# A change to a kernel

A Trainium2 kernel in raw Bass for eight cores. Each change is traced through the code before it is run; then its result is given, and at the end why.

## The inputs

From the reference program:

~~~python
kernel_name = 'mk_recurrent_d2_jaxref_1024_1cded3'
~~~

The reference program's inputs, by name, type and shape, before any split over the cores:

~~~text
L0_attn_x: float32 [8, 2048, 1024]
L0_attn_Wq: float32 [16, 64, 1024]
L0_attn_bq: float32 [16, 64]
L0_attn_Wk: float32 [16, 64, 1024]
L0_attn_bk: float32 [16, 64]
L0_attn_Wv: float32 [16, 64, 1024]
L0_attn_bv: float32 [16, 64]
L0_ffn_w_gate: float32 [2816, 1024]
L0_ffn_w_up: float32 [2816, 1024]
L0_ffn_w_down: float32 [1024, 2816]
L1_attn_norm_w: float32 [1024]
L1_attn_A_w: float32 [1024, 1024]
L1_attn_A_b: float32 [1024]
L1_attn_B_w: float32 [1024, 1024]
L1_attn_C_w: float32 [1024, 1024]
L1_attn_D_w: float32 [1024, 1024]
L1_attn_out_w: float32 [1024, 1024]
L1_attn_out_b: float32 [1024]
L1_ffn_norm_weight: float32 [1024]
L1_ffn_gate_w: float32 [8, 1024]
L1_ffn_w1: float32 [8, 2048, 1024]
L1_ffn_b1: float32 [8, 2048]
L1_ffn_w2: float32 [8, 1024, 2048]
L1_ffn_b2: float32 [8, 1024]
~~~

## The kernel

This version passes the check below. Parts that the changes do not touch are left out, as marked.

~~~python
import itertools
import numpy as np
import ml_dtypes
import concourse.bass as bass
import concourse.mybir as mybir
from concourse.bass_types import AP
from concourse.bass_utils import run_bass_kernel_spmd
F32 = mybir.dt.float32
BF16 = mybir.dt.bfloat16
I32 = mybir.dt.int32
I16 = mybir.dt.int16
AF = mybir.ActivationFunctionType
ALU = mybir.AluOpType
AX = mybir.AxisListType
B, S, D = 8, 2048, 1024
NT = S // 128
ND = D // 128
# ... lines 18 to 23 left out
KB = 1024
# ... lines 25 to 54 left out
def run_block(nc, sems, narrative):
    with nc.Block() as block:
        @block.sync
        def _(e):
            narrative(Prog("sync", e, sems))
        @block.gpsimd
        def _(e):
            narrative(Prog("gpsimd", e, sems))
        @block.tensor
        def _(e):
            narrative(Prog("tensor", e, sems))
        @block.vector
        def _(e):
            narrative(Prog("vector", e, sems))
        @block.scalar
        def _(e):
# ... lines 71 to 73 left out
SEM_NAMES = ["sx0", "sx1", "sw0", "sw1", "sw2", "sw3", "gw0", "gw1", "gw2",
             "gw3", "gpd", "sac", "sb2", "ted", "ved", "sed", "std0", "std1",
             "stx0", "stx1", "pod", "scs", "zfs", "lxc", "bvs", "xls", "sls",
             "wdl", "tls", "zls", "zst", "tst", "tris", "obrs"]
SEM_GROUPS = {"rings": 8, "wfs": 4, "ows": 2, "xts": 8, "xrs": 3, "b2s": 2, "oss": 2, "gas": 4,
              "fin": 4, "wqs": 10, "lxs": 5, "lxg": 4, "wls": 3, "wss": 2, "sos": 2, "wgs": 6,
              "x1l": 2, "x1w": 2}
SEM_NAMES += [f"{g}{i}" for g, n in SEM_GROUPS.items() for i in range(n)]
class _NSWrap:
# ... lines 83 to 85 left out
    def alloc_sbuf_tensor(self, name, shape, dtype, **kw):
        return self._nc.alloc_sbuf_tensor(self._pfx + name, shape, dtype, **kw)
# ... lines 88 to 100 left out
def done_by(inst, ctr, n=1):
    inst.then_inc(ctr.h, n)
    return (ctr, ctr.bump(n))
def after(eng, *tokens):
    for t in tokens:
        if t is not None:
            eng.wait_ge(t[0].h, t[1])
def make_consts(nc):
# ... lines 109 to 142 left out
    for n in ("rstd", "c0", "a1", "c1", "a2", "c2", "rq", "m1", "m2", "mx", "wt1", "wt2"):
# ... lines 144 to 150 left out
    const("ps2", [128, NT], I32)
    const("cnt", [128, 1], F32)
    const("cry", [128, 4], F32)
    const("flag", [128, 1], I32)
    return cs, cur[0]
CAP = 640
# ... lines 157 to 163 stand in the diff
    x_h = dram["x1"]
    w_h = dram["wabcd_t"]
    o_h = dram["out"]
    xs_h = dram["xs"]
    os_h = dram["os"]
    w1_h = dram["w1T"]
# ... lines 170 to 174 left out
    mv, bst, rstd, c0, a1, c1, a2, c2, rq = (cs[n] for n in (
        "mv", "bs1", "rstd", "c0", "a1", "c1", "a2", "c2", "rq"))
    nn, sq, rr, lg, pw, mneg = (cs[n] for n in ("nn", "sq", "rr", "lg", "pw", "mneg"))
    m1, m2, mx, wt1, wt2, ps1, ps2, cnt, flag = (cs[n] for n in (
        "m1", "m2", "mx", "wt1", "wt2", "ps1", "ps2", "cnt", "flag"))
    W8 = NT * NE
    def place(name, shape, dtype, off):
        return nc.alloc_sbuf_tensor_at(pfx + name, shape, dtype, offset=off)
    zTa = big
    hTa = big + 32 * KB
    ra = big + 64 * KB
    qa = big + 128 * KB
    assert qa + 64 * KB <= SBUF_END, qa + 64 * KB
    zT = place("zT", [128, NT * D], BF16, zTa)
    hT = place("hT", [128, ND * S], BF16, hTa)
    tall = place("tall", [128, NT * D], BF16, big + 132 * KB)
    ta, oh1, oh2, rk = (place(n, [128, W8], F32, qa + 64 * KB + 512 * i)
                        for i, n in enumerate(("ta", "oh1", "oh2", "rk")))
    msk = place("msk", [128, W8], BF16, qa + 66 * KB)
    obr = place("obr", [1, D], BF16, qa + 62 * KB)
    ring = [place(f"ring{i}", [128, 4096], BF16, ra + 8 * KB * (3, 4, 5, 6, 7, 0, 1, 2)[i])
            for i in range(8)]
    hTe = place("hTe", [128, 16 * CAP], BF16, qa)
    b2b = [place(f"b2b{i}", [128, D], F32, qa + (20 + 4 * i) * KB) for i in range(2)]
    ost = [place(f"ost{i}", [128, D], F32, qa + (28 + 4 * i) * KB) for i in range(2)]
    xTe = [place(f"xTe{i}", [128, ND * CAP], BF16, qa + (46 - 10 * i) * KB)
           for i in range(2)]
    xrow = [place(f"xrow{i}", [128, D], BF16, qa + (56 + 2 * i) * KB) for i in range(3)]
    def gate_set(tag, goff, woff, foff):
        gs = {}
        for k, n in enumerate("abcd"):
            gs[n] = [place(f"g{n}{tag}{i}", [128, 512], F32,
                           goff + (4 * k + 2 * i) * KB) for i in range(2)]
        gs["wb"] = [place(f"wb{tag}{i}", [128, 4 * D], BF16, o) for i, o in enumerate(woff)]
        gs["wf"] = [place(f"wf{tag}{i}", [128, D], F32, o) for i, o in enumerate(foff)]
        return gs
# ... lines 211 to 220 stand in the diff
    xt2 = [place(f"xt2{i}", [128, D], F32, zTa + i * 4 * KB) for i in range(4)]
    ot = [place(f"ot{i}", [128, D], F32, zTa + (16 + i * 4) * KB) for i in range(4)]
    owT = [place(f"owT{i}", [128, ND * D // 2], BF16, qa + (36 + 18 * i) * KB)
           for i in range(2)]
    def b3(t, n, w):
        b = t[:]
        return AP(b.tensor, b.offset, [list(b.ap[0]), [1, n], [0, w]])
    def r3(t):
        return t[:].rearrange("p (t e) -> p t e", e=NE)
    def rc3(k):
        b = rcs[:]
        return AP(b.tensor, b.offset + k * NE, [list(b.ap[0]), [0, NT], [1, NE]])
# ... lines 233 to 235 left out
    def start(p, bank, fb_free, bufs, k_nw2, k_id, k_pw):
        V, A, T, G, Y = p.ve, p.se, p.te, p.gp, p.sy
# ... lines 238 to 241 left out
        k_tri = done_by(G.dma_start(out=tri[:], in_=dram["tri"].ap()), p.tris, 16)
# ... lines 243 to 245 left out
        k_gw = done_by(V.tensor_tensor(
            gws[:].rearrange("p (j e) -> p j e", e=NE),
            gwf[:].rearrange("p (j e) -> p j e", e=NE), b3(nw2a, ND, NE),
            ALU.mult), p.ved)
# ... lines 250 to 256 left out
        def norm(t, x_, k_x1, k_x1f):
# ... lines 258 to 265 left out
            V.tensor_scalar(mneg[:, 0:1], mean, -1.0, None, ALU.mult)
            V.tensor_scalar(rr[:, 0:1], var, 1e-5, None, ALU.add)
# ... lines 268 to 270 left out
            V.tensor_tensor(sq[:, 1:2], var, sq[:, 0:1], ALU.mult)
            V.drain()
            V.tensor_scalar(rr[:, 1:2], sq[:, 1:2], 1e-5, None, ALU.add)
            V.tensor_scalar(rr[:, 2:3], sq[:, 1:2], 1e-6, None, ALU.add)
            k = done_by(V.tensor_scalar(rr[:, 3:4], sq[:, 1:2], 1e-5, None, ALU.add), p.ved)
            after(G, k, k_pw)
            k = done_by(G.tensor_tensor(nn[:], rr[:], pw[:], ALU.pow), p.pod)
            yield
            after(A, k)
            def scaled(out, in_, by):
                return A.activation(out, in_, AF.Identity, scale=by)
            A.activation(rstd[:, col], nn[:, 0:1], AF.Identity, scale=1.0)
# ... lines 283 to 285 left out
            k = done_by(scaled(c0[:, col], mneg[:, 0:1], nn[:, 0:1]), p.sed)
            after(A, k)
            scaled(c1[:, col], c0[:, col], nn[:, 1:2])
            k = done_by(scaled(c2[:, col], c0[:, col], nn[:, 2:3]), p.sed)
            after(A, k, k_ztr.get(t - 1))
            k_z = done_by(A.activation(zb[:], x_[:], AF.Identity, bias=c1[:, col],
                                       scale=a1[:, col]), p.sed)
            after(A, k_t.get(t - 1))
            k_x1f[t] = done_by(A.activation(xr[:], x_[:], AF.Identity, bias=c2[:, col],
                                            scale=a2[:, col]), p.sed)
            after(G, k_x1f[t], k_tst.get(t - 1), k_nw2 if t == 0 else None)
            k_t[t] = done_by(G.tensor_tensor(tb[:], xr[:], nw2b[:], ALU.mult), p.pod)
# ... lines 298 to 300 left out
            yield
# ... lines 302 to 313 left out
            yield
# ... lines 315 to 322 left out
            fb_free[b] = k_lg[t] = done_by(V.tensor_scalar(
                lg[:, t * NE:(t + 1) * NE], pq[b][:, 0:NE], rq[:, col], None, ALU.mult),
                p.ved)
            yield
        ab_tok = {}
# ... lines 328 to 331 left out
        def load_abcd(nk, w, gs, *room):
            i = wf_n.get(id(gs), 0)
            wf_n[id(gs)] = i + 1
            sl = i % len(gs["wf"])
            after(Y, wf_free.get((id(gs), sl)), *room)
            k_wf[nk, w] = sl, done_by(Y.dma_start(out=gs["wf"][sl][:], in_=w_h.ap()[nk, w]),
                                      p.wfs[sl], 16)
        def cast_abcd(nk, w, gs, *room):
            wb = gs["wb"][nk % len(gs["wb"])]
            sl, k = k_wf[nk, w]
            after(V, k, ab_free.get(nk - len(gs["wb"])), *room)
            wf_free[id(gs), sl] = ab_tok[nk, w] = done_by(V.tensor_tensor(
                wb[:, w * D:(w + 1) * D].rearrange("p (j n) -> p j n", j=ND),
                gs["wf"][sl][:].rearrange("p (j n) -> p j n", j=ND), b3(nwa, ND, 128),
                ALU.mult), p.ved)
        k_bank = {}
# ... lines 348 to 353 stand in the diff
            after(Y, k_zst[4 * c + 3], k_zst[4 * c + 2], *room)
# ... lines 355 to 366 stand in the diff
                    inst = T.matmul(bank[:], wb[:, w * D + j * 128: w * D + (j + 1) * 128],
                                    strided_ap(zT, ch * 4 * D + j * 128,
# ... lines 369 to 386 stand in the diff
                    else:
                        inst = A.activation(g_[:], bank[:], AF.Sigmoid)
# ... lines 389 to 395 stand in the diff
                    V.drain()
                    if nk < K0:
                        V.tensor_copy(cry[:, nk:nk + 1], carry[nk])
# ... lines 399 to 408 stand in the diff
        def load_piece():
            k = piece_next[0]
            if k >= 8 * NE:
                return
            piece_next[0] += 1
            e, i = k // 8, k % 8
            if k >= 8:
                after(G, piece_free[k - 8])
# ... lines 417 to 425 left out
                    [:, 4 * q:4 * q + 4, :]
            piece_tok[k] = done_by(G.dma_start(out=d_, in_=s_), sem, 16)
        l1 = L1()
        l1.norm = norm
        l1.k_bank = k_bank
        l1.load_z = load_z
# ... lines 432 to 439 stand in the diff
            after(Y, k_dn, k_lg[last], k_t[last], k_zst[last], k_zst[last - 1],
                  k_xst[last], k_xst[last - 1])
            for c in range(4):
                after(Y, k_tst[4 * c + 3])
                k_tl[c] = done_by(Y.dma_start(
                    out=tall[:, c * 4 * D:(c + 1) * 4 * D].rearrange("p (t d) -> p t d", t=4),
                    in_=dram["trow"].ap()[c * 512:(c + 1) * 512, :]
                    .rearrange("(t p) d -> p t d", p=128)), p.xts[4 + c], 16)
            after(G, k_dn)
            k_cast = done_by(G.dma_start(out=obr[:], in_=dram["outb_row"].ap()), p.obrs, 16)
            def top(src, one, best):
# ... lines 451 to 454 left out
                V.tensor_tensor(r3(rk), r3(rk), rc3(0), ALU.mult)
# ... lines 456 to 460 left out
            after(V, k_lg[last])
            top(lg, oh1, m1)
            V.scalar_tensor_tensor(ta[:], oh1[:], -1e30, lg[:], ALU.mult, ALU.add)
            V.drain()
            top(ta, oh2, m2)
            k_m = done_by(V.tensor_tensor(msk[:], oh1[:], oh2[:], ALU.add), p.ved)
# ... lines 467 to 475 stand in the diff
                                start=False, stop=(s == NT - 1))
            done_by(inst, p.ted)
            ctp = pq[6]
            for tc in range(NT):
                inst = T.matmul(ctp[:, 0:NE], ones[:], msk[:, tc * NE:(tc + 1) * NE],
                                start=(tc == 0), stop=(tc == NT - 1))
            k_rk = done_by(inst, p.ted)
            after(V, k_rk)
            V.tensor_scalar(ta[:], rkp[:, 0:W8], float(CAP), 1e6, ALU.is_ge, ALU.mult)
            V.tensor_tensor(r3(rk), rkp[:, 0:W8].rearrange("p (t e) -> p t e", e=NE),
                            rc3(1), ALU.add)
            V.tensor_reduce(cnt[:], ctp[:, 0:NE], axis=AX.X, op=ALU.max)
            V.drain()
            V.tensor_tensor(rk[:], rk[:], ta[:], ALU.add)
            V.tensor_scalar(flag[:], cnt[:], float(CAP), None, ALU.is_gt)
            V.drain()
            V.tensor_tensor(oh1[:], oh1[:], rk[:], ALU.mult)
            V.tensor_tensor(oh2[:], oh2[:], rk[:], ALU.mult)
            V.drain()
            V.tensor_reduce(m1[:], r3(oh1), axis=AX.X, op=ALU.add)
            V.tensor_reduce(m2[:], r3(oh2), axis=AX.X, op=ALU.add)
            V.drain()
            V.tensor_copy(ps1[:], m1[:])
            k_pos = done_by(V.tensor_copy(ps2[:], m2[:]), p.ved)
            last_slot = G.to_reg(SLOTS - 1)
            after(G, k_pos, k_fill)
            for tc in range(NT):
                after(G, k_tl[tc // 4])
                for ps in (ps1, ps2):
                    k_sc = done_by(G.indirect_dma_start(
# ... lines 506 to 513 stand in the diff
            V.tensor_scalar(wt1[:], wt2[:], 1.0, None, ALU.add)
            V.drain()
# ... lines 516 to 522 stand in the diff
            n_row = [0]
            blocks = [(e, blk) for e in range(NE) for blk in range(NBLK)]
            k_row = {}
            def load_rows():
                k = n_row[0]
                if k == len(blocks):
# ... lines 529 to 549 stand in the diff
            k_b2 = {}
            b2_free = {}
            def load_b2(e):
                after(Y, b2_free.get(e - 2), k_sc if e < 2 else None)
                k_b2[e] = done_by(Y.dma_start(
                    out=b2b[e % 2][:],
                    in_=b2_h.ap()[:, e * D:(e + 1) * D].partition_broadcast(128)),
# ... lines 557 to 566 stand in the diff
            k_mm2 = {}
            k_o = {}
            ost_n = [0]
            for e in range(NE):
                load_b2(e)
                if e == NE - 1:
                    k_room = xrow_free[(NE * NBLK - 1) % 3]
                    for w in (3, 1, 0, 2):
                        load_abcd(K0, w, g2nd, k_room)
                    for w in (3, 1, 0, 2):
                        cast_abcd(K0, w, g2nd, k_room)
                after(T, k_xT[e])
                for hc in range(16):
# ... lines 580 to 582 left out
                    after(T, k_bank.get(b), k_bank.get(b + 1))
# ... lines 584 to 591 left out
                    k_mm = done_by(inst, p.ted)
                    if hc % 4 == 3:
                        piece_free[e * 8 + hc // 4] = k_mm
                        load_piece()
                    after(A, k_mm, k_sc if e == 0 and hc == 0 else None)
                    k_bank[b] = k_bank[b + 1] = k_h[e] = done_by(A.activation(
                        hTe[:, hc * CAP:(hc + 1) * CAP].rearrange("p (n c) -> p n c", n=2),
                        two_banks(b), AF.Gelu, bias=b1s[:, e * 16 + hc: e * 16 + hc + 1]),
# ... lines 600 to 603 left out
                for blk in range(NBLK):
                    o_ = ost[ost_n[0] % 2]
                    k_o_free = k_o.get(ost_n[0] - 2)
                    for half in range(2):
                        b = 4 + (blk % 2) * 2 + half
                        after(T, k_mm2.get(b))
                        for hc in range(16):
                            inst = T.matmul(
                                pq[b][:],
                                hTe[:, hc * CAP + blk * 128: hc * CAP + (blk + 1) * 128],
                                ring[4 + hc // 4][:, (hc % 4) * D + half * 512:
                                                  (hc % 4) * D + (half + 1) * 512],
                                start=(hc == 0), stop=(hc == 15))
                        k_mm = done_by(inst, p.ted)
                        after(V, k_mm, k_b2[e])
                        if half == 0:
                            after(V, k_o_free, k_sc if e == 0 and blk == 0 else None)
                        k_mm2[b] = done_by(V.tensor_tensor(
                            o_[:, half * 512:(half + 1) * 512], pq[b][:],
                            b2b[e % 2][:, half * 512:(half + 1) * 512], ALU.add), p.ved)
                    s0 = e * CAP + blk * 128
                    after(Y, k_mm2[b])
# ... lines 626 to 628 left out
                    if e + 1 < NE:
                        turn_rows(e + 1, blk)
                        load_rows()
                b2_free[e] = k_mm2[b]
                for q in range(4):
                    piece_free[e * 8 + 4 + q] = k_mm
                for q in range(4):
                    load_piece()
# ... lines 637 to 687 stand in the diff
                k_ow[i] = done_by(G.dma_start(
# ... lines 689 to 700 stand in the diff
                if nk == ND - 2:
                    load_ow(0, ab_free[nk])
                    load_ow(1, ab_tok[ND - 1, 2])
            k_ab = ab_free[ND - 1]
            k_ps = {}
# ... lines 706 to 712 stand in the diff
                    k_x2[tc] = done_by(Y.dma_start(
                        out=xt2[tc % 4][:], in_=x_h.ap()[tc * 128:(tc + 1) * 128, :]),
                        p.xts[tc % 4], 16)
            for tc in range(3):
                load_x(tc)
# ... lines 718 to 730 stand in the diff
                        inst = T.matmul(pq[b][:], hT[:, j * S + tc * 128: j * S + (tc + 1) * 128],
                                        owT[j // 4][:, (j % 4) * D + half * 512: (j % 4) * D + (half + 1) * 512],
                                        start=False, stop=(j == ND - 1))
                    k_y = done_by(inst, p.ted)
                    after(V, k_y, k_n)
                    o_ = ot[r][:, half * 512:(half + 1) * 512]
                    k_ps[b] = done_by(V.tensor_tensor(o_, pq[b][:], o_, ALU.add), p.ved)
                V.drain()
                after(V, k_gy[tc])
                k_m = done_by(V.tensor_tensor(ot[r][:], ot[r][:], gy[:, tc * D:(tc + 1) * D],
                                              ALU.mult), p.ved)
                after(G, k_m, k_x2[tc])
                k_x2f[tc] = done_by(G.tensor_tensor(ot[r][:], ot[r][:], xt2[r][:], ALU.add),
                                    p.pod)
                after(Y, k_x2f[tc])
                k_st[tc] = done_by(Y.dma_start(out=o_h.ap()[tc * 128:(tc + 1) * 128, :],
                                               in_=ot[r][:]), p.fin[r], 16)
            after(Y, *(k_st[NT - 4 + i] for i in range(4)))
            return flag
        l1.rest = rest
# ... lines 751 to 753 left out
def make_l0(nc, dram, pq, psum, cs, big, make_l1_, pfx="a_"):
    x_h = dram["x"]
# ... lines 756 to 759 left out
    def place(name, shape, dtype, off):
        return nc.alloc_sbuf_tensor_at(pfx + name, shape, dtype, offset=off)
# ... lines 762 to 765 left out
    w_at = big
# ... lines 767 to 808 left out
    def narrative(p):
        V, A, T, G, Y = p.ve, p.se, p.te, p.gp, p.sy
        for t, h in ((ident, "ident"), (negm, "negm")):
            k_id = done_by(G.dma_start(out=t[:], in_=dram[h].ap()), p.gpd, 16)
# ... lines 813 to 817 left out
        for i, (n, g, col, w) in enumerate(pieces):
            k_w[n, g] = done_by(G.dma_start(
# ... lines 820 to 822 left out
            if (n, g) == ("v", 0):
                k_bv = done_by(G.dma_start(
# ... lines 825 to 830 left out
        def load_x(i):
# ... lines 832 to 834 left out
            k_ld[i] = done_by(Y.dma_start(out=(xf + [xt2])[n][:],
                                          in_=x_h.ap()[i * 128:(i + 1) * 128, :]), p.lxs[n], 16)
# ... lines 837 to 847 left out
        def bn(i):
# ... lines 849 to 856 left out
            k = done_by(V.tensor_scalar(ve0[:, i:i + 1], mv0[:, 2 * i + 1:2 * i + 2], 1e-5,
                                        None, ALU.add), p.ved)
            after(G, k, k_pw)
            k = done_by(G.tensor_tensor(rs0[:, i:i + 1], ve0[:, i:i + 1], pw[:, 0:1],
                                        ALU.pow), p.pod)
            yield
            after(V, k)
            k_st[i] = done_by(V.scalar_tensor_tensor(
                nm0[:, i:i + 1], mv0[:, 2 * i:2 * i + 1], -1.0, rs0[:, i:i + 1],
                ALU.mult, ALU.mult), p.ved)
# ... lines 867 to 882 left out
        def norm_tile(i):
            buf = (xf + [xt2])[x_buf(i)]
            after(A, k_ld[i], k_st[i], k_tr.get(i - 2))
            k_xf[i] = done_by(A.activation(xnb[i % 2][:], buf[:], AF.Identity,
                                           bias=nm0[:, i:i + 1], scale=rs0[:, i:i + 1]),
                              p.sed)
        def turn_tile(i):
# ... lines 890 to 892 left out
            assert c < 2 or all(tag in done for tag, _ in chunk_tasks(c - 2))
            after(T, k_xf[i], k_id if i == 0 else None)
            for j in range(ND):
                inst = T.transpose(bk[:, j * 128:(j + 1) * 128],
                                   xnb[i % 2][:, j * 128:(j + 1) * 128], ident[:])
                if j == 3:
                    yield
# ... lines 900 to 904 left out
            yield
        def qk_group(which, c, hp):
# ... lines 907 to 910 left out
            for j in range(ND):
# ... lines 912 to 915 left out
                if j % 2 == 1 and j < ND - 1:
                    yield
# ... lines 918 to 920 left out
            if which == "q":
                after(A, qk_last.get(c - 2))
                fb_free[b] = k_q[c, hp] = done_by(A.activation(
                    dst[:, hp * 512:(hp + 1) * 512], pq[b], AF.Identity,
                    bias=bqs[:, hp:hp + 1], scale=0.125), p.sed)
            else:
                fb_free[b] = k_k[c, hp] = done_by(A.activation(
                    dst[:, hp * S + c * 512: hp * S + (c + 1) * 512], pq[b], AF.Identity,
                    bias=bks[:, hp:hp + 1], scale=1.0), p.sed)
            yield
# ... lines 931 to 980 left out
        k_row = {}
# ... lines 982 to 1028 left out
        def x_norm(t):
            after(A, k_ld[t])
            k_xf[t] = done_by(A.activation(qb[2][:, 0:D], qb[2][:, 0:D], AF.Identity,
                                           bias=nm0[:, t:t + 1], scale=rs0[:, t:t + 1]), p.sed)
# ... lines 1033 to 1042 left out
        def load_unit(u):
            if u < len(units):
                src, w, _ = units[u]
# ... lines 1046 to 1049 left out
        def turn_unit(u, k):
            _, w, dst = units[u]
# ... lines 1052 to 1071 left out
        def quant_units():
            load_unit(0)
            load_unit(1)
            k_m = {}
# ... lines 1076 to 1123 left out
        gs = [bn(i) for i in range(4)]
# ... lines 1125 to 1315 left out
        l1 = new_l1(p, bank, fb_free, dict(zb=zb, zTt=zTt, tb=tb, xr=xr, nw2b=nw2b), k_nw2, k_id, k_pw)
# ... lines 1317 to 1320 left out
        k_hT = {}
        k_dn = {}
# ... lines 1323 to 1328 left out
        k_gs = {}
        k_xst = {}
        k_sbf = {}
        def x_turn(t):
# ... lines 1333 to 1340 left out
            fb_free[b] = k_xqT[t] = done_by(A.activation(xqT[t % 2][:], bk, AF.Identity,
                                                         scale=1.0), p.sed)
        def gate_up(t, s):
# ... lines 1344 to 1348 left out
            for half in range(2):
                after(T, k_h.get((half, s % 2)))
                for j in range(ND):
                    inst = T.matmul(pq[b + half][:, 0:w], xqT[t % 2][:, j * 128:(j + 1) * 128],
                                    strided_ap(wg, (2 * i0 + half) * D + j * 128,
# ... lines 1354 to 1356 left out
                if half == 0:
# ... lines 1358 to 1364 left out
            k_h[1, s % 2] = k_g[hf] = done_by(V.tensor_tensor(d_, pq[b + 1][:, 0:w], d_,
                                                              ALU.mult), p.ved)
        def h_turn(t, hf):
# ... lines 1368 to 1370 left out
            for c0, n in ((11 * hf, 8), (11 * hf + 8, 3)):
                b = bank()
                bk = pq[b].bitcast(BF16)
                for c in range(n):
                    o0 = (c0 + c - 11 * hf) * 128
# ... lines 1376 to 1378 left out
                after(A, k, k_dn.get(t - 1))
                fb_free[b] = k_hT[t] = done_by(A.activation(
                    hqT[:, c0 * 128:(c0 + n) * 128], bk[:, 0:n * 128], AF.Identity, scale=1.0),
                    p.sed)
        def tail_loads(t):
# ... lines 1384 to 1388 left out
            after(Y, k_x1f.get(t - 2), k_xst.get(t - 2))
            k_x1l[t] = done_by(Y.dma_start(out=x1t[t % 2][:],
                                           in_=x_h.ap()[t * 128:(t + 1) * 128, :]),
                               p.x1l[t % 2], 16)
        def down(t, half):
            after(T, k_hT[t], k_wd if t == 0 else None, k_gs.get(t - 1))
            for c in range(NI):
                inst = T.matmul(pq[4 + half], hqT[:, c * 128:(c + 1) * 128],
                                strided_ap(wd, half * 4 * FFN_I + c * 128,
                                           [[FFN_I, 4], [1, 128]]),
                                start=(c == 0), stop=(c == NI - 1))
            k_dn[t] = done_by(inst, p.ted)
        def gate_silu(t):
            after(A, k_dn[t], k_sg.get(t - 1))
            k_gs[t] = done_by(A.activation(gb[:], psum[:, 2048:3072], AF.Silu), p.sed)
        def residual(t):
            after(V, k_gs[t], k_sl[t])
            k_sbf[t] = k = done_by(V.tensor_tensor(gb[:], gb[:], sb[:], ALU.mult), p.ved)
            after(G, k, k_x1l[t])
            k_sg[t] = k_x1[t] = done_by(G.tensor_tensor(x1t[t % 2][:], x1t[t % 2][:], gb[:],
                                                        ALU.add), p.pod)
        def x1_store(t):
            after(Y, k_x1[t])
            k_xst[t] = done_by(Y.dma_start(out=x1_h.ap()[t * 128:(t + 1) * 128, :],
                                           in_=x1t[t % 2][:]), p.x1w[t % 2], 16)
        k_zero = done_by(G.memset(zt[:], 0.0), p.pod)
# ... lines 1415 to 1428 left out
        k_fill = None
        for t in range(NT):
            prev, more, done_, last_ = t > 0, t + 1 < NT, t > 1, t == NT - 1
            nrm = l1.norm(t - 2, x1t[t % 2], k_x1, k_x1f) if done_ else iter(())
            if done_:
                gate_silu(t - 2)
# ... lines 1435 to 1468 left out
            k_fill = zero_piece(t - 2) or k_fill
            next(nrm, None)
# ... lines 1471 to 1477 left out
            next(nrm, None)
# ... lines 1479 to 1487 left out
            next(nrm, None)
# ... lines 1489 to 1491 left out
            next(nrm, None)
            k_c[1] = quant_c(k, 1, HW)
        l1.k_bank.update({0: k_h[0, 0], 1: k_h[1, 0], 2: k_h[0, 1], 3: k_h[1, 1]})
        t = NT - 1
        gate_silu(t - 1)
# ... lines 1497 to 1505 left out
        l1.group(0, 0)
        nrm = l1.norm(t - 1, x1t[(t - 1) % 2], k_x1, k_x1f)
        next(nrm)
# ... lines 1509 to 1514 left out
        next(nrm)
        next(nrm)
        down(t, 1)
        next(nrm)
        gate_silu(t)
        residual(t)
        after(G, k_dn[t])
        for i in range(3):
            l1.load_piece()
        x1_store(t)
        l1.cast_w(1, 0)
        l1.cast_w(1, 2)
        l1.load_w(2, 3)
        l1.load_w(2, 1)
# ... lines 1529 to 1545 stand in the diff
    p.ve.bn_stats(stt[:, 6:12], xtile[:, 512:1024])
    p.ve.drain()
    p.ve.bn_aggr(stt[:, 12:14], stt[:, 0:12])
    p.ve.drain()
    p.ve.tensor_scalar(stt[:, 14:15], stt[:, 13:14], eps, None, ALU.add) \
        .then_inc(p.ved.h, 1)
# ... lines 1552 to 1558 left out
    p.ve.scalar_tensor_tensor(stt[:, 12:13], stt[:, 12:13], -1.0,
                              stt[:, 15:16], ALU.mult, ALU.mult) \
# ... lines 1561 to 1563 left out
    inst = p.se.activation(xn_out, xtile, AF.Identity,
                           bias=stt[:, 12:13], scale=stt[:, 15:16])
    if out2 is not None:
        inst = p.se.activation(out2, xtile, AF.Identity,
                               bias=stt[:, 12:13], scale=stt[:, 15:16])
    return inst
def make_l1_attn(nc, dram, pq, pfx="c_"):
    x_h = dram["x1"]
# ... lines 1572 to 1587 left out
    owT = nc.alloc_sbuf_tensor("owT", [128, ND * D], BF16)
# ... lines 1589 to 1592 left out
    obr = nc.alloc_sbuf_tensor("obr", [1, D], BF16)
# ... lines 1594 to 1603 left out
    def narrative(p):
# ... lines 1605 to 1612 left out
        for j in range(ND):
            p.gp.dma_start(out=owT[:, j * D:(j + 1) * D],
# ... lines 1615 to 1623 left out
        for (dst, row) in ((nwb, nwr), (obb, obr)):
            for vh in range(2):
# ... lines 1626 to 1633 left out
                p.se.activation(dst[:, vh * 512:(vh + 1) * 512], bank[:],
                                AF.Identity, scale=1.0).then_inc(p.sed.h, 1)
                se_bc.append(p.sed.bump())
# ... lines 1637 to 1644 left out
        for i in range(NT):
# ... lines 1646 to 1649 left out
            p.sy.dma_start(out=xt[sl][:], in_=x_h.ap()[i * 128:(i + 1) * 128, :]) \
# ... lines 1651 to 1657 left out
            se_xn.append(p.sed.bump())
# ... lines 1659 to 1667 left out
            p.ve.tensor_scalar(stt[:, 1:2], stt[:, 0:1], 1.0 / D, 1e-5,
                               ALU.mult, ALU.add).then_inc(p.ved.h, 1)
# ... lines 1670 to 1680 left out
            p.ve.tensor_tensor(tmp[:], xn1t[sl][:], nwb[:], ALU.mult) \
# ... lines 1682 to 1684 left out
            p.se.activation(xn2b[sl][:], tmp[:], AF.Identity,
                            scale=stt[:, 2:3]).then_inc(p.sed.h, 1)
# ... lines 1687 to 1689 left out
            ve_x2.append(p.ved.v)
# ... lines 1691 to 1699 left out
            te_tr.append(p.ted.bump())
# ... lines 1701 to 1704 left out
            ve_evac.append(p.ved.bump())
# ... lines 1706 to 1712 left out
        for nk in range(ND):
# ... lines 1714 to 1726 left out
            for w in range(4):
                for ch in range(4):
                    bank = pq[(w * 4 + ch) % 2]
                    if not (nk == 0 and w == 0 and ch < 2):
                        p.te.wait_ge(p.sed.h, se_ev[(w * 4 + ch - 2) % 100]
                                     if False else se_gprev2)
                    for j in range(ND):
                        inst = p.te.matmul(
                            bank[:],
                            wsl[sl][:, (w * ND + j) * 128:(w * ND + j + 1) * 128],
                            xn2T[:, j * S + ch * 512: j * S + (ch + 1) * 512],
# ... lines 1738 to 1741 left out
                    if w == 0:
                        p.se.wait_ge(p.ved.h, ve_dbprev) if ve_dbprev else None
                        p.se.activation(ga[:, ch * 512:(ch + 1) * 512], bank[:],
                                        AF.Sigmoid, bias=ab_sb[:, nk:nk + 1]) \
                            .then_inc(p.sed.h, 1)
                    elif w == 1:
                        p.se.activation(gb_[:, ch * 512:(ch + 1) * 512], bank[:],
                                        AF.Identity, scale=1.0).then_inc(p.sed.h, 1)
                    elif w == 2:
                        p.se.activation(gc[:, ch * 512:(ch + 1) * 512], bank[:],
                                        AF.Sigmoid).then_inc(p.sed.h, 1)
                    else:
                        p.se.activation(gd[:, ch * 512:(ch + 1) * 512], bank[:],
                                        AF.Sigmoid).then_inc(p.sed.h, 1)
# ... lines 1756 to 1765 left out
            p.ve.tensor_tensor(hT[:, nk * S:(nk + 1) * S], gc[:], hs_[:],
                               ALU.mult).then_inc(p.ved.h, 1)
# ... lines 1768 to 1771 left out
        for tc in range(NT):
            sl = tc % 2
            b0 = pq[2 + (tc % 2) * 2]
# ... lines 1775 to 1821 left out
def make_l1_ffn(nc, dram, pq, pfx="d_"):
    x_h = dram["x1"]
# ... lines 1824 to 1860 left out
    def narrative(p):
# ... lines 1862 to 1880 left out
        for vh in range(2):
# ... lines 1882 to 1887 left out
            p.se.activation(nwb[:, vh * 512:(vh + 1) * 512], bank[:],
                            AF.Identity, scale=1.0).then_inc(p.sed.h, 1)
# ... lines 1890 to 1895 left out
        for i in range(NT):
# ... lines 1897 to 1912 left out
            p.ve.tensor_scalar(stt[:, 1:2], stt[:, 0:1], 1.0 / D, 1e-6,
                               ALU.mult, ALU.add).then_inc(p.ved.h, 1)
# ... lines 1915 to 1929 left out
            p.se.activation(tb[sl][:], tmp[:], AF.Identity,
                            scale=stt[:, 2:3]).then_inc(p.sed.h, 1)
# ... lines 1932 to 1951 left out
        for tc in range(NT):
# ... lines 1953 to 1964 left out
            p.se.activation(gl[:, tc * NE:(tc + 1) * NE], bank[:, 0:NE],
                            AF.Identity, scale=1.0).then_inc(p.sed.h, 1)
# ... lines 1967 to 1969 left out
        for tc in range(NT):
# ... lines 1971 to 1996 left out
            p.ve.tensor_scalar(c8, c8, gsc[:, 12:13], None, ALU.mult) \
# ... lines 1998 to 2006 left out
        for e in range(NE):
# ... lines 2008 to 2014 left out
            for q in range(4):
# ... lines 2016 to 2025 left out
                w1qv.append((sq, sq.bump(16)))
# ... lines 2027 to 2035 left out
            for vh in range(2):
# ... lines 2037 to 2041 left out
                p.se.activation(b2b[:, vh * 512:(vh + 1) * 512], bank[:],
                                AF.Identity, scale=1.0).then_inc(p.sed.h, 1)
                se_b2prev = p.sed.bump()
            for hf in range(4):
# ... lines 2046 to 2048 left out
                for hc in range(NHC2):
# ... lines 2050 to 2067 left out
                    p.se.activation(
                        hTh[:, hc * 512:(hc + 1) * 512],
                        bank[:], AF.Gelu, bias=b1s[:, e * 16 + hc: e * 16 + hc + 1]) \
# ... lines 2071 to 2076 left out
                for tr in range(4):
                    tc = hf * 4 + tr
                    for dh in range(2):
# ... lines 2080 to 2100 left out
                        p.ve.scalar_tensor_tensor(a_sl, bank[:], ce, a_sl,
                                                  ALU.mult, ALU.add)
                        p.ve.drain()
                        p.ve.scalar_tensor_tensor(
                            a_sl, b2b[:, dh * 512:(dh + 1) * 512], ce, a_sl,
                            ALU.mult, ALU.add).then_inc(p.ved.h, 1)
# ... lines 2107 to 2116 left out
        for tc in range(NT):
# ... lines 2118 to 2123 left out
            p.sy.dma_start(out=xt[sl][:], in_=x_h.ap()[tc * 128:(tc + 1) * 128, :]) \
# ... lines 2125 to 2144 left out
            p.ve.tensor_tensor(otb[sl][:], s1b[sl][:], tdst, ALU.mult)
            p.ve.drain()
            p.ve.tensor_tensor(otb[sl][:], xt[sl][:], otb[sl][:], ALU.add) \
# ... lines 2148 to 2173 left out
def build_fused():
# ... lines 2175 to 2186 left out
    base = nc.sbuf_base
    narrC = make_l1_attn(nc, dram, pq)
    nc.sbuf_base = base
    narrD = make_l1_ffn(nc, dram, pq)
    nc.sbuf_base = base
    cs, big = make_consts(nc)
# ... lines 2193 to 2200 stand in the diff
            phase_barrier(p)
            narrD(p)
    run_block(nc, sems, narrative)
    return nc
def _prep_inputs(inputs):
    x = np.ascontiguousarray(np.asarray(inputs["L0_attn_x"], dtype=np.float32))
# ... lines 2207 to 2278 left out
~~~

## The check

Each version is built for the chip and then run in the instruction-level simulator with its race detector on. The run must end, and the outputs must be finite and agree with the reference within bounds. A version can fail by a data race, a semaphore race, a deadlock, NaN or inf, wrong values, a read of memory that it has not written, or a refusal by the build. The simulator fills memory that was never written with NaN and refuses most reads of bytes that still belong to an earlier tile.

## Change 1, to the kernel above

~~~diff
--- before.py
+++ after.py
@@ -157,7 +157,7 @@
 NBLK = CAP // 128
 SLOTS = NE * CAP
 HALF = CAP // 2
-K0 = 3
+K0 = 4
 class L1:
     pass
 def make_l1(nc, dram, pq, cs, big, spare, pfx="e_"):
@@ -211,10 +211,12 @@
     cry = cs["cry"]
     fin = qa + 68352
     assert fin + 8 * KB <= SBUF_END
-    g1st = gate_set("p", hTa + 12 * KB, [big + (60 + 8 * i) * KB for i in range(K0)],
+    g1st = gate_set("p", hTa + 12 * KB, [big + (60 + 8 * i) * KB for i in range(3)],
                     (spare, hTa + 8 * KB, big + 84 * KB))
     g2nd = gate_set("q", qa, (qa + 36 * KB, qa + 46 * KB),
                     (qa + 54 * KB, qa + 58 * KB, fin, fin + 4 * KB))
+    ga3 = [place(f"ga3{i}", [128, 512], F32, fin + 2 * i * KB) for i in range(2)]
+    sg = place("sg", [128, D], F32, qa + 32 * KB)
     gy = place("gy", [128, NT * D], F32, ra)
     gb0 = [place(f"gb0{i}", [128, D], F32, qa + (16 + 8 * i) * KB) for i in range(2)]
     gb1 = [place(f"gb1{i}", [128, D], F32, qa + (20 + 8 * i) * KB) for i in range(2)]
@@ -348,6 +350,7 @@
         k_g = {n: {} for n in "abcd"}
         n_ch = [0]
         k_hT = {}
+        k_hs = {}
         k_zl = {}
         carry = {}
         def load_z(c, *room):
@@ -355,12 +358,13 @@
             k_zl[c] = done_by(Y.dma_start(out=zT[:, c * 4 * D:(c + 1) * 4 * D],
                                           in_=dram["z_img"].ap()[:, c * 4 * D:(c + 1) * 4 * D]),
                               p.xts[c], 16)
-        def group(nk, ch, gs):
+        def group(nk, ch, gs, *room):
             wb = gs["wb"][nk % len(gs["wb"])]
             r = n_ch[0] % 2
             n_ch[0] += 1
+            b0 = 4 * r if nk >= K0 else 0
             for n, w in (("d", 3), ("b", 1), ("a", 0), ("c", 2)):
-                b = "dbac".index(n)
+                b = b0 + "dbac".index(n)
                 bank = pq[b]
                 after(T, k_bank.get(b), ab_tok[nk, w], k_zl[ch])
                 for j in range(ND):
@@ -369,18 +373,19 @@
                                                [[D, 4], [1, 128]]),
                                     start=(j == 0), stop=(j == ND - 1))
                 k_mm = done_by(inst, p.ted)
-                g_ = gs[n][r]
+                g_ = ga3[r] if (n, nk) == ("a", 3) else gs[n][r]
                 if n == "b":
                     after(V, k_mm, k_g["d"][r])
                     k_bank[b] = k_g["b"][r] = done_by(V.tensor_tensor(
                         g_[:], bank[:], gs["d"][r][:], ALU.mult), p.ved)
                     V.drain()
+                    yield
                     continue
                 if n == "d":
                     after(A, k_mm, k_g["b"].get(r))
                     inst = A.activation(g_[:], bank[:], AF.Sigmoid)
                 else:
-                    after(A, k_mm, k_hT.get(r))
+                    after(A, k_mm, k_hT.get(r), *room)
                     if n == "a":
                         inst = A.activation(g_[:], bank[:], AF.Sigmoid,
                                             bias=abs_[:, nk:nk + 1])
@@ -389,7 +394,7 @@
                 k_bank[b] = k_g[n][r] = done_by(inst, p.sed)
                 if n == "a":
                     after(V, k_g["a"][r])
-                    V.tensor_tensor_scan(gs["b"][r][:], gs["a"][r][:], gs["b"][r][:],
+                    V.tensor_tensor_scan(gs["b"][r][:], g_[:], gs["b"][r][:],
                                          zcol[:] if ch == 0 else carry[nk],
                                          ALU.mult, ALU.add)
                     carry[nk] = gs["b"][r][:, 511:512]
@@ -399,10 +404,14 @@
                         carry[nk] = cry[:, nk:nk + 1]
                 elif n == "c":
                     after(V, k_g["c"][r])
-                    k_hT[r] = done_by(V.tensor_tensor(
+                    k_hT[r] = k_hs[nk, ch] = done_by(V.tensor_tensor(
                         hT[:, nk * S + ch * 512: nk * S + (ch + 1) * 512],
                         gs["c"][r][:], gs["b"][r][:], ALU.mult), p.ved)
+                yield
             ab_free[nk] = k_mm
+        def whole(*a):
+            for _ in group(*a):
+                pass
         piece_tok = {}
         piece_free = {}
         piece_next = [0]
@@ -432,8 +441,9 @@
         l1.load_piece = load_piece
         l1.load_w = lambda nk, w, *room: load_abcd(nk, w, g1st, *room)
         l1.cast_w = lambda nk, w, *room: cast_abcd(nk, w, g1st, *room)
-        l1.group = lambda nk, ch: group(nk, ch, g1st)
-        def rest(k_dn, k_xst, k_fill):
+        l1.group = lambda nk, ch: whole(nk, ch, g1st)
+        l1.parts = lambda nk, ch: group(nk, ch, g1st)
+        def rest(k_dn, k_gs, k_xst, k_fill):
             last = NT - 1
             load_z(3)
             k_tl = {}
@@ -467,9 +477,11 @@
             k_wt = done_by(V.tensor_tensor(wt2[:], m2[:], m1[:], ALU.subtract), p.ved)
             for w in (0, 2):
                 cast_abcd(2, w, g1st)
-            group(1, 0, g1st)
+            for w in (3, 1, 0):
+                load_abcd(3, w, g1st)
+            whole(1, 1, g1st)
             rkp = pq[7]
-            after(T, k_m, k_tri)
+            after(T, k_m, k_tri, k_gs)
             T.matmul(rkp[:, 0:W8], tri[:], msk[:], start=True, stop=False)
             for s in range(1, NT):
                 inst = T.matmul(rkp[:, s * NE:W8], ones[:], msk[:, 0:W8 - s * NE],
@@ -506,8 +518,15 @@
                         out=xs_h.ap(), out_offset=bass.IndirectOffsetOnAxis(ps[:, tc:tc + 1], 0),
                         in_=tall[:, tc * D:(tc + 1) * D], in_offset=None,
                         bounds_check=last_slot, oob_is_err=False), p.scs, 16)
-            for nk, ch in ((1, 1), (1, 2), (0, 3), (1, 3), (2, 0), (2, 1), (2, 2), (2, 3)):
-                group(nk, ch, g1st)
+            for nk, ch in ((1, 2), (0, 3), (1, 3)):
+                whole(nk, ch, g1st)
+            for w in (3, 1):
+                cast_abcd(3, w, g1st)
+            load_abcd(3, 2, g1st)
+            whole(2, 0, g1st)
+            for w in (0, 2):
+                cast_abcd(3, w, g1st)
+            whole(2, 1, g1st)
             after(A, k_wt)
             k_ex = done_by(A.activation(wt2[:], wt2[:], AF.Exp), p.sed)
             after(V, k_ex)
@@ -516,7 +535,6 @@
             V.reciprocal(wt1[:], wt1[:])
             V.drain()
             V.tensor_tensor(wt2[:], wt2[:], wt1[:], ALU.mult)
-            k_first = k_hT[(n_ch[0] - 1) % 2]
             xrow_free = {}
             k_xT = {}
             bank_tr = {}
@@ -529,21 +547,21 @@
                     return
                 n_row[0] += 1
                 e, blk = blocks[k]
-                after(Y, xrow_free.get(k % 3), k_sc if k < 3 else None)
+                after(Y, xrow_free.get(k % 3), *((k_sc, ab_tok[3, 2]) if k < 3 else ()))
                 s0 = e * CAP + blk * 128
                 k_row[k] = done_by(Y.dma_start(
                     out=xrow[k % 3][:], in_=xs_h.ap()[s0:s0 + 128, :]), p.xrs[k % 3], 16)
             def turn_rows(e, blk):
                 k = e * NBLK + blk
                 row = xrow[k % 3]
-                b = blk % 4
+                b = blk % 4 + (4 if e == 0 else 0)
                 bank = pq[b][:].bitcast(BF16)
-                after(T, k_row[k], k_bank.get(b))
+                after(T, k_row[k], k_bank.get(b), k_pos if k == 0 else None)
                 for j in range(ND):
                     inst = T.transpose(bank[:, j * 128:(j + 1) * 128],
                                        row[:, j * 128:(j + 1) * 128], ident[:])
                 k_tt = xrow_free[k % 3] = done_by(inst, p.ted)
-                after(A, k_tt, k_first if k == 0 else None)
+                after(A, k_tt, ab_tok[3, 2] if k == 0 else None)
                 k_bank[b] = k_xT[e] = done_by(A.activation(
                     strided_ap(xTe[e % 2], blk * 128, [[CAP, ND], [1, 128]]),
                     bank.rearrange("p (j c) -> p j c", j=ND), AF.Identity, scale=1.0), p.sed)
@@ -557,10 +575,26 @@
                     p.b2s[e % 2], 16)
             for blk in range(3):
                 load_rows()
-            for blk in range(NBLK):
-                turn_rows(0, blk)
-                load_rows()
-            after(G, k_first)
+            for nk, ch in ((2, 2), (2, 3), (3, 0), (3, 1)):
+                whole(nk, ch, g1st, k_dn, k_fill)
+            whole(3, 2, g1st)
+            turn_rows(0, 0)
+            load_rows()
+            turn_rows(0, 1)
+            load_rows()
+            last_g = group(3, 3, g1st)
+            next(last_g)
+            next(last_g)
+            turn_rows(0, 2)
+            load_rows()
+            next(last_g)
+            turn_rows(0, 3)
+            load_rows()
+            for _ in last_g:
+                pass
+            turn_rows(0, 4)
+            load_rows()
+            after(G, k_hs[3, 3])
             for i in range(3):
                 load_piece()
             k_h = {}
@@ -637,51 +671,63 @@
             k_moe = k_mm
             k_oall = [k_o[ost_n[0] - 2], k_o[ost_n[0] - 1]]
             k_gy = {}
-            gb_free = {}
             k_xg = {}
+            k_xn = {}
+            k_in = {}
+            k_mix = {}
+            def load_gate_x(tc):
+                if tc < NT:
+                    after(Y, k_moe if tc == 0 else None)
+                    k_xg[tc] = done_by(Y.dma_start(
+                        out=gy[:, tc * D:(tc + 1) * D],
+                        in_=x_h.ap()[tc * 128:(tc + 1) * 128, :]), p.xts[tc % 8], 16)
             def gather_pair(tc):
+                if tc >= NT:
+                    return
                 r = tc % 2
-                after(Y, k_moe if tc == 0 else None)
-                k_xg[tc] = done_by(Y.dma_start(
-                    out=gy[:, tc * D:(tc + 1) * D], in_=x_h.ap()[tc * 128:(tc + 1) * 128, :]),
-                    p.xts[tc % 8], 16)
                 after(G, *(k_oall if tc == 0 else ()))
-                after(G, gb_free.get(tc - 2))
-                ks = []
+                after(G, k_mix.get(tc - 2))
+                k_in[tc] = []
                 for n, (ps, buf) in enumerate(((ps1, gb0), (ps2, gb1))):
-                    ks.append(done_by(G.indirect_dma_start(
+                    k_in[tc].append(done_by(G.indirect_dma_start(
                         out=buf[r][:], out_offset=None, in_=os_h.ap(),
                         in_offset=bass.IndirectOffsetOnAxis(ps[:, tc:tc + 1], 0),
                         bounds_check=last_slot, oob_is_err=False), p.gas[2 * r + n], 16))
-                return ks
-            def gate_tile(tc, ks):
+            def gate_norm(tc):
+                g_ = gy[:, tc * D:(tc + 1) * D]
+                after(A, k_xg[tc])
+                k_xn[tc] = done_by(A.activation(g_, g_, AF.Identity, bias=c0[:, tc:tc + 1],
+                                                scale=rstd[:, tc:tc + 1]), p.sed)
+            def gate_mix(tc):
                 r = tc % 2
                 g_ = gy[:, tc * D:(tc + 1) * D]
-                after(A, k_xg[tc])
-                k = done_by(A.activation(g_, g_, AF.Identity, bias=c0[:, tc:tc + 1],
-                                         scale=rstd[:, tc:tc + 1]), p.sed)
-                after(V, k, *ks)
+                after(V, k_xn[tc], *k_in[tc])
                 V.scalar_tensor_tensor(g_, gb0[r][:], wt1[:, tc:tc + 1], g_,
                                        ALU.mult, ALU.add)
                 V.drain()
-                k = done_by(V.scalar_tensor_tensor(g_, gb1[r][:], wt2[:, tc:tc + 1], g_,
-                                                   ALU.mult, ALU.add), p.ved)
-                after(A, k)
-                k = done_by(A.activation(gb1[r][:], g_, AF.Sigmoid), p.sed)
+                k_mix[tc] = done_by(V.scalar_tensor_tensor(
+                    g_, gb1[r][:], wt2[:, tc:tc + 1], g_, ALU.mult, ALU.add), p.ved)
+            def gate_silu(tc):
+                g_ = gy[:, tc * D:(tc + 1) * D]
+                after(A, k_mix[tc], k_gy.get(tc - 1))
+                k = done_by(A.activation(sg[:], g_, AF.Sigmoid), p.sed)
                 after(G, k)
-                k_gy[tc] = gb_free[tc] = done_by(G.tensor_tensor(g_, g_, gb1[r][:], ALU.mult),
-                                                 p.pod)
-            k_pair = {}
+                k_gy[tc] = done_by(G.tensor_tensor(g_, g_, sg[:], ALU.mult), p.pod)
             for tc in range(2):
-                k_pair[tc] = gather_pair(tc)
+                load_gate_x(tc)
+                gather_pair(tc)
             seen = [0]
             def gate_step():
+                tc = seen[0]
                 seen[0] += 1
-                tc = seen[0] - 3
-                if 0 <= tc < NT:
-                    gate_tile(tc, k_pair[tc])
-                    if tc + 2 < NT:
-                        k_pair[tc + 2] = gather_pair(tc + 2)
+                load_gate_x(tc + 2)
+                if 0 <= tc - 3 < NT:
+                    gate_silu(tc - 3)
+                if 0 <= tc - 2 < NT:
+                    gate_mix(tc - 2)
+                    gather_pair(tc)
+                if tc < NT:
+                    gate_norm(tc)
             k_ow = {}
             def load_ow(i, k):
                 after(G, k)
@@ -689,12 +735,13 @@
                     out=owT[i][:].rearrange("p (j n) -> p j n", j=4),
                     in_=dram["outwT"].ap()[i * 512:(i + 1) * 512, :]
                     .rearrange("(j p) n -> p j n", p=128)), p.ows[i], 16)
+            k_bank.update(k_mm2)
             for nk in range(K0, ND):
                 order_ = (3, 1, 0, 2) if nk + 1 < ND else ()
                 for w in order_:
                     load_abcd(nk + 1, w, g2nd)
                 for ch in range(4):
-                    group(nk, ch, g2nd)
+                    whole(nk, ch, g2nd)
                     if order_:
                         cast_abcd(nk + 1, order_[ch], g2nd)
                     gate_step()
@@ -706,7 +753,7 @@
             k_x2 = {}
             k_x2f = {}
             k_st = {}
-            after(T, k_ow[0], k_ow[1], k_hT[0], k_hT[1], k_cast)
+            after(T, k_ow[0], k_ow[1], k_cast)
             def load_x(tc):
                 if tc < NT:
                     after(Y, k_ab if tc == 0 else None, k_x2f.get(tc - 4))
@@ -718,13 +765,17 @@
             for tc in range(NT):
                 r = tc % 4
                 load_x(tc + 3)
+                if tc < 3:
+                    gate_step()
+                if tc % 4 == 0:
+                    after(T, k_hs[ND - 1, tc // 4])
                 after(A, k_x2[tc], k_st.get(tc - 4), k_ab if tc == 0 else None)
                 k_n = done_by(A.activation(ot[r][:], xt2[r][:], AF.Identity,
                                            bias=c0[:, tc:tc + 1], scale=rstd[:, tc:tc + 1]),
                               p.sed)
                 for half in range(2):
-                    b = 4 + (tc % 2) * 2 + half
-                    after(T, k_ps.get(b), k_mm2.get(b))
+                    b = (tc % 2) * 2 + half
+                    after(T, k_ps.get(b), k_bank.get(b))
                     T.matmul(pq[b][:], ones[0:1, :], obr[:, half * 512:(half + 1) * 512],
                              start=True, stop=False)
                     for j in range(ND):
@@ -1529,17 +1580,28 @@
         l1.group(0, 1)
         nrm = l1.norm(t, x1t[t % 2], k_x1, k_x1f)
         next(nrm)
+        g = l1.parts(0, 2)
+        next(g)
+        next(g)
+        next(nrm)
+        next(g)
+        next(g)
+        next(g, None)
         l1.cast_w(2, 3)
         l1.cast_w(2, 1)
         l1.load_w(2, 0)
         l1.load_w(2, 2)
-        l1.group(0, 2)
+        g = l1.parts(1, 0)
+        next(g)
+        next(g)
         next(nrm)
-        next(nrm)
+        next(g)
+        next(g)
+        next(g, None)
         next(nrm)
         for i in range(2):
             l1.load_piece()
-        return l1, k_dn[NT - 1], k_xst, k_fill
+        return l1, k_dn[NT - 1], k_gs[NT - 1], k_xst, k_fill
     return narrative
 def _emit_layernorm(p, xn_out, xtile, stt, eps=1e-5, out2=None):
     p.ve.bn_stats(stt[:, 0:6], xtile[:, 0:512])
@@ -2193,8 +2255,8 @@
     layer0 = make_l0(nc, dram, pq, psum, cs, big,
                      lambda spare: make_l1(nc, dram, pq, cs, big, spare))
     def narrative(p):
-        l1, k_dn, k_xst, k_fill = layer0(p)
-        over = l1.rest(k_dn, k_xst, k_fill)
+        l1, k_dn, k_gs, k_xst, k_fill = layer0(p)
+        over = l1.rest(k_dn, k_gs, k_xst, k_fill)
         with p.eng.If(p.eng.value_load(over[0:1, 0:1])):
             phase_barrier(p)
             narrC(p)
~~~

### Trace

1. Hunks in order.
 - `K0 = 4`: four column groups use `g1st`.
 - Places: wb p stays at three slots; new `ga3` at fin (2 x 2 KB), `sg` at qa+32K (4 KB).
 - `group` becomes a generator with `*room`, banks `b0 = 4*r` for nk >= 4, and a `k_hs` token per chunk.
 - `l1.parts`, `whole`, and `k_gs` passed into `rest`.
 - `rest`: loads and casts of nk 3; groups reordered; `turn_rows` for e = 0 on banks 4-7.
 - Gate phase split into `load_gate_x`, `gather_pair`, `gate_norm`, `gate_mix`, `gate_silu`; sems `xts[tc % 8]`, `gas`.
 - Output stage on banks 0-3, waits `k_hs`, three extra `gate_step` calls.
 - Layer 0 tail: groups (0,2) and (1,0) interleaved with `norm`.

2. Does nk 3 find its weights intact? wb index is 3 % 3 = 0; the cast waits `ab_free[0]`, set at the end of (0,3), which is emitted earlier. On the printed order the last loads take slots (2,3)->2, (2,1)->0, (2,0)->1, (2,2)->2, if the first eight loads were the four of nk 0 and the four of nk 1. Then (3,3)->0, (3,1)->1, (3,0)->2 and (3,2)->0. Each load waits the slot's preceding cast, all already emitted. Closed.

3. Does hT overwrite something live? hT nk 2 lies at big+40..44K, the bytes of wf slot 1. Its last tenant (3,1) is cast on V before `whole(2, 0)`, whose V multiply writes hT. hT nk 3 lies at big+44..48K, over the p gates a0 and a1; nk 3 writes its a into `ga3`, and the scans of (2,3) precede on V. b0 starts at 48K. `cry` has four columns, enough for nk 3. Closed.

4. Who else owns `ga3` at fin? A waits `k_dn, k_fill` in the groups from (2,2), before the first write in (3,0). The L0 tenants are in lines left out. Its later tenant, wf q slots 2 and 3, is loaded in e = 7 behind `k_room`, a T token after many V evacuations. `sg` covers qa+32..36K, where ost1 was: A writes it after `k_mix`, which follows gathers that wait `k_oall`. wb q starts at qa+36K. Closed on printed lines.

5. Generator counts: d, b, a and c each yield once, four in all; `next(g, None)` runs `ab_free[nk] = k_mm`. `nrm` gets 1 + 1 + 1 + 1 calls, as in the old tail. `carry` for nk < 4 comes from `cry`, so interleaving does not spoil it.

6. Banks. `turn_rows(0, blk)` uses 4,5,6,7,4. Banks 4 and 5 were read by A in the last `gate_silu`; T waits `k_gs` before the rank matmuls. Banks 6 and 7 were read by V; T waits `k_pos` at k = 0. Block 4 waits `k_bank[4]`. The second matmul of e = 0 writes 4-7 after `k_xT[0]`, the last A evacuation, ordered by that count. `k_bank.update(k_mm2)` carries the V tokens to the groups with r = 1. Output banks 0-3 wait `k_bank`, holding the evacuations of (7,2). `k_hs[7, tc // 4]` covers the hT chunk, earlier nk being earlier on V. Closed.

7. Gate buffers. `gate_step` runs 16 times in the group loop and 3 in the output stage, tc = 0..18; silu reaches 15 at 18. gb pairs are reused after `k_mix[tc-2]`; `sg` after `k_gy[tc-1]`. gy load 0 waits `k_moe`. Data are ordered.

8. Semaphores of the gate loads. `load_gate_x(tc)` increments `xts[tc % 8]` by 16, and only tc 0 waits on Y. Is each wait on `k_xg[tc]` past before load tc+8 is issued? At step s Y issues load s+2, and A waits for load s in `gate_norm(s)`. Y's only brakes in the loop are `load_abcd` waits on `wf_free`.

9. First trips: at nk 5 (step 4) Y waits cast (5,2), emitted after group (4,3) and before step 3. V got there only after A's evacuations of (4,3), so norms 0..2 are past. Steps 4..7 issue loads 6, 7, 8, 9; loads 8 and 9 need norms 0 and 1. Closed.

10. Middle: at nk 6 (step 8) Y waits cast (6,2), after group (5,3), before step 7. Norms 0..6 are past. Steps 8..11 issue loads 10..13, needing norms 2..5. Closed.

11. Last: at nk 7 `order_` is empty, so Y has no wait. Step 12 issues load 14, needing norm 6: covered by step 10. Step 13 issues load 15 on `xts[7]`, needing norm 7. Norm 7 sits in step 7, after cast (6,2); nothing Y waited for says that A passed it, or that load 7 completed. The weight tokens that Y waited for come before norm 7, and the gathers and mix of tile 7 come later.

12. Does the shared sync queue order the two loads? The Trainium skill's page on DMA bandwidth and descriptors says completion is not FIFO per issuing engine, and that two DMAs in flight on one semaphore can meet a wait with the later one's increments. So A's wait for load 7 can be met partly by load 15.

13. Was that gap present before? Formerly load s was issued at step s from nk 3, twenty steps. Loads 12..15 fell in nk 6, behind cast (6,2) after step 10, when tiles through 8 had been waited for; they needed 4..7. The new two-step lead and the later start push load 15 into the brakeless nk 7 with only norms to 6 known. The gap is new.

14. Other sharers of xts: `load_x` waits `k_ab`, behind A evacuations of (7,1), so norm 11 is past and sems 0-3 are free. The first three late pieces wait `k_hs[3, 3]`, covering wb p and wf slot 2.

15. The data paths close. The one unclosed place is `xts[7]`: load 15 is not ordered with the wait for load 7, independent of values. Forecast: the race check reports a semaphore race there; a pass is possible only if the checker does not model this overlap.

Verdict before the run: it fails with a semaphore race (chance of passing: 22 in 100).

### Result

The version read memory that it had not written, or went out of bounds.

~~~text
RuntimeError: Attempt to read data for sbuf tensor e_xTe1_165 (id: 178) accessed memory that's potentially conflicting with
  - e_wbq0_191 (line 182, 
~~~

## Trying a fix

The read is of `e_xTe1`; the conflicting owner is `e_wbq0`. "line 182" ends a cut message, so its meaning stays open. `xTe1` fills qa+36..46K and serves e = 7. In e = 7 `cast_abcd(K0, ...)` writes slot K0 % 2 before that expert's matmuls. `K0 = 3` chose slot 1, qa+46..54K, on the dead `xTe0`; `K0 = 4` chooses slot 0, qa+36..44K. The repair must return nk 4 to qa+46K. Swapping `xTe` would instead put wf q0, qa+54..58K, on live bytes. Swapping wb moves nk 7 to qa+36K, where `owT[0]` loads after only `ab_free[6]`, so `owT[0]` must follow nk 6 to qa+46K; `owT[1]` stays at qa+54K. Separately, load 15 needs norm 7 first, as trace step 13 says.

~~~diff
--- before.py
+++ after.py
@@ -214,5 +214,5 @@
     g1st = gate_set("p", hTa + 12 * KB, [big + (60 + 8 * i) * KB for i in range(3)],
                     (spare, hTa + 8 * KB, big + 84 * KB))
-    g2nd = gate_set("q", qa, (qa + 36 * KB, qa + 46 * KB),
+    g2nd = gate_set("q", qa, (qa + 46 * KB, qa + 36 * KB),
                     (qa + 54 * KB, qa + 58 * KB, fin, fin + 4 * KB))
     ga3 = [place(f"ga3{i}", [128, 512], F32, fin + 2 * i * KB) for i in range(2)]
@@ -223,5 +223,5 @@
     xt2 = [place(f"xt2{i}", [128, D], F32, zTa + i * 4 * KB) for i in range(4)]
     ot = [place(f"ot{i}", [128, D], F32, zTa + (16 + i * 4) * KB) for i in range(4)]
-    owT = [place(f"owT{i}", [128, ND * D // 2], BF16, qa + (36 + 18 * i) * KB)
+    owT = [place(f"owT{i}", [128, ND * D // 2], BF16, qa + (46 + 8 * i) * KB)
            for i in range(2)]
     def b3(t, n, w):
@@ -678,5 +678,5 @@
             def load_gate_x(tc):
                 if tc < NT:
-                    after(Y, k_moe if tc == 0 else None)
+                    after(Y, k_moe if tc == 0 else None, k_xn.get(tc - 8))
                     k_xg[tc] = done_by(Y.dma_start(
                         out=gy[:, tc * D:(tc + 1) * D],
~~~

Weights of nk 4 and 6 use qa+46K, those of 5 and 7 qa+36K. Cast 5 follows V's evacuation of group (4,0), hence the last read of `xTe1`. The `owT` tiles fill qa+46..62K, below `obr`. Each gate load from 8 on now waits for norm tc-8, emitted six steps earlier, so no wait cycle appears. The main risk is another fault hidden behind this early stop, in the new groups or in lines left out. Chance of passing: 72 in 100.

The patched version passed the check.

The run confirms the new places of the wb and `owT` slots; on a chip the patched version was not run. "serves e = 7" rests on NE = 8, a guess at a left-out line. The word "must" above is too strong: moving the early casts behind the last expert's first matmuls, with a wait on them, would also protect `xTe1`. The patch cures the fault. The wait on `k_xn.get(tc - 8)` was not tested alone; steps 9 to 11 show that it adds needed order for load 15 alone. No part of the change is given up.

## Why change 1 failed

A wait placed before a write protects only the readers that come before its token. `k_room` is the last row transpose on the tensor queue: the preceding expert's matmuls lie before it, the last expert's after. Before the change the early casts hit the preceding expert's buffer, so that queue order protected them. A chip would be harmed too (not run): the last expert could multiply gate weights in place of its tokens.

The trace in hindsight. Step 2 followed nk % 3 through the p buffers only, and no step did the same for q. Step 4 came nearest with "wb q starts at qa+36K. Closed", having compared that address with `sg` alone. It named `k_room` only for the wf q slots at fin, and never asked whether that token covers the readers under the early casts. Step 15's "The data paths close" is therefore false: `xts[7]` was not the one unclosed place.

Step 4 also counts wf q slot 3 as a later tenant of `ga3`. That slot starts at fin+4K, where `ga3` ends, so only slot 2 shares its bytes; nothing turned on this.

The gap in steps 11 to 13 recounts correctly: load 15 is issued at step 13, and Y's last brake proves only norms 0 to 6. The words "new two-step lead" in step 13 are wrong: the old code also issued load s two steps before the norm of tile s, at step s against step s+2, so what opened the gap is the later start. The failing run stopped on the read of `xTe[1]` and says nothing about this gap. The patched version closes it with `k_xn.get(tc - 8)`, but its pass does not show that the check would have reported it.

To carry over. When a change alters which buffer a write takes, as by shifting the first index of a loop that picks buffers by remainder, recompute the byte range of every write that moves, and check that waits or drains, together with the queue order before a waited token, put it after every earlier use of those bytes.
